# A change to a kernel

A Trainium2 kernel in Tile for eight cores. Each change is traced through the code before it is run; then its result is given, and at the end why.

## The inputs

From the reference program:

~~~python
kernel_name = 'mk_adj_resnorm_d1_adj_r2_a13a8f'
_drawn_inputs = setup_float32
def setup_float32(seed: int=0):
    np.random.seed(seed)
    _w = jnp.asarray
    def _rec_inputs():
        import jax
        import jax.numpy as jnp
        _gk = jax.random.key(0)
        x = -0.0001538 + 1 * jax.random.normal(jax.random.fold_in(_gk, 1), (128, 128, 384), jnp.float32)
        _a = jax.random.bernoulli(jax.random.fold_in(_gk, 2), 0.0625, (128, 128, 128))
        _a = jnp.logical_or(_a, jnp.swapaxes(_a, -1, -2))
        _a = jnp.logical_or(_a, jnp.eye(128, dtype=bool))
        _af = _a.astype(jnp.float32)
        _af = _af * jax.random.uniform(jax.random.fold_in(_gk, 3), (128, 128, 128), jnp.float32, 0.05, 4.42607)
        adj = _af
        return (x, adj)
    x, adj = _rec_inputs()
    def _L0_gnn_setup():
        import jax, jax.numpy as jnp
        import numpy as np
        NUM_HEADS = 12
        HIDDEN = 384
        HEAD = HIDDEN // NUM_HEADS
        SCALE = HIDDEN ** (-0.5)
        key = jax.random.key(0)
        ks = jax.random.split(key, 8)
        B, N = (16, 256)
        std = HIDDEN ** (-0.5)
        return {'x': jax.random.normal(ks[0], (B, N, HIDDEN), dtype=jnp.float32), 'encoding_bias': jax.random.normal(ks[1], (B, N, N), dtype=jnp.float32), 'Wq': jax.random.normal(ks[2], (HIDDEN, HIDDEN), dtype=jnp.float32) * std, 'Wk': jax.random.normal(ks[3], (HIDDEN, HIDDEN), dtype=jnp.float32) * std, 'Wv': jax.random.normal(ks[4], (HIDDEN, HIDDEN), dtype=jnp.float32) * std, 'bv': jax.random.normal(ks[5], (HIDDEN,), dtype=jnp.float32) * 0.01, 'Wo': jax.random.normal(ks[6], (HIDDEN, HIDDEN), dtype=jnp.float32) * std, 'bo': jax.random.normal(ks[7], (HIDDEN,), dtype=jnp.float32) * 0.01}
    _L0_gnn_all = _L0_gnn_setup()
    _L0_gnn_in = {k: v for k, v in _L0_gnn_all.items() if k in ('Wq', 'Wk', 'Wv', 'bv', 'Wo', 'bo')}
    del _L0_gnn_all
    return {'x': x, 'adj': adj, 'L0_gnn_Wq': _L0_gnn_in['Wq'], 'L0_gnn_Wk': _L0_gnn_in['Wk'], 'L0_gnn_Wv': _L0_gnn_in['Wv'], 'L0_gnn_bv': _L0_gnn_in['bv'], 'L0_gnn_Wo': _L0_gnn_in['Wo'], 'L0_gnn_bo': _L0_gnn_in['bo']}
def setup_float32(seed=0):
    import zlib
    import numpy as np
    out = dict(_drawn_inputs(seed))
    spreads = {}
    factors = {'L0_gnn_bv': 5.273, 'L0_gnn_bo': 5.82}
    for name, (base, spread) in spreads.items():
        noise = np.random.default_rng([zlib.crc32(name.encode()), seed]).standard_normal(out[name].shape)
        drawn = base * np.exp(spread * noise) if base else spread * noise
        out[name] = jnp.asarray(drawn.astype(out[name].dtype))
    for name, factor in factors.items():
        out[name] = (out[name] * factor).astype(out[name].dtype)
    return out
def setup_inputs():
    return {k: jnp.asarray(v).astype(jnp.bfloat16) for k, v in setup_float32(0).items()}
~~~

## The kernel

This version passes the check below.

~~~python
from contextlib import ExitStack
from concourse import bass, mybir
from concourse.libnrt import (
    PhysicalAddress,
    get_dma_mask_from_physical,
    logical_to_physical_core_id,
)
from concourse.masks import make_identity
BF = mybir.dt.bfloat16
F32 = mybir.dt.float32
ACT = mybir.ActivationFunctionType
ALU = mybir.AluOpType
ENG = mybir.EngineType
NB = 16
GROUPS = (1, 2, 3, 4, 4, 2)
BUFS = 3
GMAX = max(GROUPS)
NG = len(GROUPS)
START = [sum(GROUPS[:g]) for g in range(NG)]
WHERE = [(g, i) for g in range(NG) for i in range(GROUPS[g])]
H = 12
D = 32
C = 384
N = 128
SCALE = C ** (-0.5)
EPS = 1e-5
CHUNKS = [(1, 0, 128)] * 15 + [(1, 0, 64), (0, 64, 128)]
LAST = [sum(c[0] for c in CHUNKS[: k + 1]) - 1 for k in range(len(CHUNKS))]
ARMS = 256
RLO, RHI, ALIM = 1e-30, 1e15, 30.0
WARM = 6
def input_shard_spec():
    return {}
def _send_plan(arm):
    node = arm.node_id_4 if hasattr(arm, "node_id_4") else arm.pa.node_id
    first = arm.logical - arm.logical % 8
    rank = arm.logical % 8
    src = arm.pa.phys
    dst = logical_to_physical_core_id(first, node & 1, trn_type="TRN2")
    return rank, PhysicalAddress.from_phys(dst), get_dma_mask_from_physical(src % 128, dst)
PRIO = dict(
    xt=-2.87, xe=-2.81, ea=-9.12, qk=-1.46, qe=10.99, pv=0.66,
    ve=8.8, S=-8.65, exp=11.3, P=-0.04, PV=-6.39, on=-12.06,
    pt=-2.65, ot=-2.79, po=-4.15, y=-1.83, sq=15.91, rs=-20.43,
    ln=14.83, xc=-1.12, send=-12.64,
)
SPREAD = 0.89
def _prio(key):
    c = key[0]
    if c == "adc":
        return -10.0
    if c == "chk":
        return 99.0
    if c not in PRIO:
        return {"q": -12.0, "k": -11.0, "v": -3.0, "o": -1.5}.get(key[1] if len(key) > 1 else "", -1.0)
    if c in ("xt", "xe", "ea", "qk", "qe", "pv", "ve"):
        g = key[1]
        if g == 0:
            return -10 + 0.1 * PRIO[c]
        n = GROUPS[g]
        if c in ("xt", "xe", "ea"):
            i = 0.4 * key[2] / n
        elif c in ("qk", "qe"):
            i = 0.4 + 0.4 * ((3 if key[2] == "k" else 0) + key[3]) / 6
        else:
            i = 0.8 + 0.25 * key[2]
        return START[g] + SPREAD * (i - 1) * n + PRIO[c]
    return key[1] + PRIO[c]
class Sched:
    LAT = 0.2
    COLD = 5.6
    LOOK = 0.0
    SLOTS = {"m": 4, "s": 1}
    def __init__(self):
        self.ops, self.end, self.eng_of = {}, {}, {}
    def load(self, key, when):
        self.end[key] = when
        self.eng_of[key] = "-"
    def op(self, key, engs, fn, deps, alloc=(), frees=()):
        self.ops[key] = (engs, fn, deps, _prio(key), list(alloc), list(frees), len(self.ops))
    def run(self):
        readers = {}
        for key, o in self.ops.items():
            for f in o[5]:
                readers.setdefault(f, []).append(key)
        free = {"P": 0.0, "A": 0.0, "D": 0.0, "G": 0.0}
        hist = {"m": [], "s": []}
        left = dict(self.ops)
        out = []
        while left:
            cands = {}
            for key, (engs, fn, deps, prio, alloc, frees, idx) in left.items():
                if any(d not in self.end for d in deps):
                    continue
                slot, ok = 0.0, True
                need = {}
                for pool in alloc:
                    need[pool] = need.get(pool, 0) + 1
                for pool, n in need.items():
                    h = hist[pool]
                    for j in range(n):
                        pos = len(h) + j - self.SLOTS[pool]
                        if pos >= 0:
                            for r in readers[h[pos]]:
                                if r not in self.end:
                                    ok = False
                                else:
                                    slot = max(slot, self.end[r] + self.LAT)
                if not ok:
                    continue
                best = None
                for e, cst in engs.items():
                    t = max(free[e], slot)
                    for d in deps:
                        t = max(t, self.end[d] + (0.0 if self.eng_of[d] == e else self.LAT))
                    if best is None or t + cst < best[0] + best[2]:
                        best = (t, e, cst)
                cands[key] = (best, prio, idx)
            byeng = {}
            for key, (best, prio, idx) in cands.items():
                byeng.setdefault(best[1], []).append((best[0], prio, idx, key, best[2]))
            pick = None
            for e, lst in byeng.items():
                t0 = min(c[0] for c in lst)
                sel = min((c for c in lst if c[0] <= t0 + self.LOOK), key=lambda c: (c[1], c[2]))
                if pick is None or sel[0] < pick[1][0]:
                    pick = (e, sel)
            if pick is None:
                raise RuntimeError("no schedule")
            e, (t, prio, idx, key, cst) = pick
            o = left.pop(key)
            if e == "P" and t < self.COLD:
                cst *= 1.6
            free[e] = t + cst
            self.end[key] = t + cst
            self.eng_of[key] = e
            n = len(o[4])
            for j, pool in enumerate(o[4]):
                hist[pool].append(key if n == 1 else key + (j,))
            out.append((t, len(out), key, e, o[1]))
        out.sort(key=lambda r: (r[0], r[1]))
        self.makespan = max(self.end.values())
        return [(key, e, fn) for _, _, key, e, fn in out]
def kernel(tc, ins, outs):
    nc = tc.nc
    x, adj, out = ins["x"], ins["adj"], outs[0]
    pid = nc.sync.partition_id()
    with ExitStack() as outer:
        cst = outer.enter_context(tc.sbuf_pool(name="cst", bufs=1))
        st = outer.enter_context(ExitStack())
        ldx = st.enter_context(tc.sbuf_pool(name="ldx", bufs=1))
        grp = st.enter_context(tc.sbuf_pool(name="grp", bufs=BUFS))
        wk = st.enter_context(tc.sbuf_pool(name="wk", bufs=2))
        ps_s = st.enter_context(tc.psum_pool(name="ps_s", bufs=1))
        ps_m = st.enter_context(tc.psum_pool(name="ps_m", bufs=4))
        w_nat = {}
        for nm in ("q", "k", "v", "o"):
            w_nat[nm] = cst.tile([128, 3, C], BF, name="wn_" + nm)
        xs = [ldx.tile([128, GROUPS[g], C], BF, name=f"x{g}") for g in range(NG)]
        ads = [ldx.tile([128, GROUPS[g], N], BF, name=f"a{g}") for g in range(NG)]
        def load_w(eng, nm, key, split=False):
            src = ins[key][:, :].rearrange("(a p) c -> p a c", p=128)
            if split:
                for a in range(3):
                    eng.dma_start(out=w_nat[nm][:, a, :], in_=src[:, a, :])
            else:
                eng.dma_start(out=w_nat[nm][:], in_=src)
        def load_g(g):
            nc.sync.dma_start(
                out=xs[g][:], in_=x[bass.ds(pid * NB + START[g], GROUPS[g]), :, :].rearrange("b n c -> n b c")
            )
            nc.sync.dma_start(
                out=ads[g][:], in_=adj[bass.ds(pid * NB + START[g], GROUPS[g]), :, :].rearrange("b n c -> n b c")
            )
        load_w(nc.scalar, "q", "L0_gnn_Wq", True)
        load_g(0)
        load_w(nc.scalar, "k", "L0_gnn_Wk")
        load_w(nc.sync, "v", "L0_gnn_Wv")
        load_w(nc.sync, "o", "L0_gnn_Wo")
        bv = cst.tile([128, 3], BF, name="bv")
        bo = cst.tile([1, C], BF, name="bo")
        nc.sync.dma_start(out=bv[:], in_=ins["L0_gnn_bv"].rearrange("(a p) -> p a", p=128))
        nc.sync.dma_start(out=bo[:], in_=ins["L0_gnn_bo"].rearrange("(o c) -> o c", o=1))
        for g in range(1, NG):
            load_g(g)
        ident = cst.tile([128, 128], BF, name="ident")
        make_identity(nc, ident[:])
        ones1 = cst.tile([1, 128], BF, name="ones1")
        nc.vector.memset(ones1[:], 1.0)
        mhalf = cst.tile([128, 1], F32, name="mhalf")
        nc.vector.memset(mhalf[:], -0.5)
        every = cst.tile([128, 8, NB, C], BF, name="every")
        c0 = cst.tile([128, C], F32, name="c0")
        warm = nc.const_aps.tensor(0.0, [128, 128], F32)
        wT = {nm: cst.tile([128, 3, C], BF, name="wT_" + nm) for nm in "qkvo"}
        vaug = [cst.tile([128, GMAX, H, D + 1], BF, name=f"vaug{i}") for i in range(BUFS)]
        for t in vaug:
            nc.vector.memset(t[:, :, :, D], 1.0)
        rall = cst.tile([128, NB, H], F32, name="rall")
        amax = cst.tile([128, NG], F32, name="amax")
        bad = cst.tile([128, 8, 32], BF, name="bad")
        nc.vector.memset(bad[:], 0.0)
        onesc = cst.tile([128, 1], BF, name="onesc")
        nc.vector.memset(onesc[:], 1.0)
        xT, qT, kT, ea, hold = {}, {}, {}, {}, {}
        def copy(eng, dst, src):
            if eng == "A":
                nc.scalar.copy(dst, src)
            else:
                nc.vector.tensor_copy(dst, src)
        def ps(key, shape, dt):
            hold[key] = ps_m.tile(shape, dt, name="m_" + str(key[0]), tag="m")
            return hold[key]
        def cost_a(n):
            return 0.051 + n * 0.000833
        def cost_d(n):
            return 0.066 + n * 0.00104
        sch = Sched()
        def add_w(nm, *when):
            for oc in range(3):
                sch.load(("w", nm, oc), when[oc % len(when)])
                def tr(eng, oc=oc):
                    p = ps(("wt", nm, oc), [128, 3, 128], BF)
                    for kc in range(3):
                        nc.tensor.transpose(p[:, kc, :], w_nat[nm][:, oc, kc * 128 : (kc + 1) * 128], ident[:])
                def ev(eng, oc=oc):
                    copy(eng, wT[nm][:, :, oc * 128 : (oc + 1) * 128], hold[("wt", nm, oc)][:])
                sch.op(("wt", nm, oc), {"P": 0.2}, tr, [("w", nm, oc)], alloc=["m"])
                sch.op(("we", nm, oc), {"A": 0.37, "D": 0.27}, ev, [("wt", nm, oc)], frees=[("wt", nm, oc)])
        def all_w(nm):
            return [("we", nm, oc) for oc in range(3)]
        def add_c0(when):
            sch.load(("w", "b"), when)
            def mm(eng):
                pc = ps(("c0",), [128, C], F32)
                for c in range(3):
                    nc.tensor.matmul(
                        pc[:],
                        lhsT=bv[:, c : c + 1].to_broadcast([128, 128]),
                        rhs=wT["o"][:, c, :],
                        start=c == 0,
                        stop=False,
                    )
                nc.tensor.matmul(pc[:], lhsT=ones1[:], rhs=bo[:], start=False, stop=True)
            def ev(eng):
                copy(eng, c0[:], hold[("c0",)][:])
            sch.op(("c0",), {"P": 0.8}, mm, all_w("o") + [("w", "b")], alloc=["m"])
            sch.op(("c0e",), {"A": 0.37, "D": 0.47}, ev, [("c0",)], frees=[("c0",)])
        def add_group(g, when):
            n = GROUPS[g]
            sch.load(("x", g), when)
            sch.load(("ad", g), when + 0.2)
            done_g = [("S", b) for b in range(START[g - BUFS], START[g - BUFS + 1])] if g >= BUFS else []
            done_v = [("PV", b) for b in range(START[g - BUFS], START[g - BUFS + 1])] if g >= BUFS else []
            done_x = (
                [("pv", g - BUFS, i) for i in range(GROUPS[g - BUFS])]
                + [("qk", g - BUFS, nm, oc) for nm in "qk" for oc in range(3)]
                if g >= BUFS
                else []
            )
            done_e = [("P", b) for b in range(START[g - BUFS], START[g - BUFS + 1])] if g >= BUFS else []
            def adc(eng):
                nc.vector.tensor_reduce(
                    amax[:, g : g + 1],
                    ads[g][:].rearrange("p b n -> p (b n)"),
                    mybir.AxisListType.X,
                    ALU.max,
                    apply_absolute_value=True,
                )
            sch.op(("adc", g), {"D": 0.08 + 0.135 * n}, adc, [("ad", g)])
            xe = []
            for b0 in range(0, n, 2):
                nb = min(2, n - b0)
                def tr(eng, b0=b0, nb=nb):
                    if g not in xT:
                        xT[g] = grp.tile([128, 3, GMAX * N], BF, name="xT")
                        ea[g] = grp.tile([128, GMAX, N], BF, name="ea")
                    p = ps(("xt", g, b0), [128, 2, 4, 128], BF)
                    for i in range(nb):
                        for kc in range(3):
                            nc.tensor.transpose(
                                p[:, i, kc, :], xs[g][:, b0 + i, kc * 128 : (kc + 1) * 128], ident[:]
                            )
                        nc.tensor.transpose(p[:, i, 3, :], ads[g][:, b0 + i, :], ident[:])
                sch.op(("xt", g, b0), {"P": 0.265 * nb}, tr, [("x", g), ("ad", g)] + done_x + done_e, alloc=["m"])
                for i in range(nb):
                    def ev(eng, b0=b0, i=i):
                        b = b0 + i
                        copy(eng, xT[g][:, :, b * N : (b + 1) * N], hold[("xt", g, b0)][:, i, 0:3, :])
                    sch.op(("xe", g, b0 + i), {"A": 0.37, "D": 0.27}, ev, [("xt", g, b0)], frees=[("xt", g, b0)])
                    xe.append(("xe", g, b0 + i))
                def eaf(eng, b0=b0, nb=nb):
                    nc.scalar.activation(ea[g][:, b0 : b0 + nb, :], hold[("xt", g, b0)][:, 0:nb, 3, :], ACT.Exp)
                sch.op(("ea", g, b0), {"A": 0.16 + 0.05 * nb}, eaf, [("xt", g, b0)], frees=[("xt", g, b0)])
            for nm in "qk":
                tab = qT if nm == "q" else kT
                for oc in range(3):
                    def mm(eng, nm=nm, oc=oc, tab=tab):
                        if g not in tab:
                            tab[g] = grp.tile([128, 3, GMAX * N], BF, name=nm + "T")
                        p = ps(("qk", g, nm, oc), [128, GMAX * N], F32)
                        for kc in range(3):
                            nc.tensor.matmul(
                                p[:, 0 : n * N],
                                lhsT=wT[nm][:, kc, oc * 128 : (oc + 1) * 128],
                                rhs=xT[g][:, kc, 0 : n * N],
                                start=kc == 0,
                                stop=kc == 2,
                            )
                    def ev(eng, nm=nm, oc=oc, tab=tab):
                        copy(eng, tab[g][:, oc, 0 : n * N], hold[("qk", g, nm, oc)][:, 0 : n * N])
                    key = ("qk", g, nm, oc)
                    sch.op(key, {"P": 0.198 * n}, mm, xe + [("we", nm, oc)] + done_g, alloc=["m"])
                    sch.op(
                        ("qe", g, nm, oc),
                        {"A": cost_a(n * N), "D": cost_d(n * N)},
                        ev,
                        [key],
                        frees=[key],
                    )
            for i in range(n):
                def mm(eng, i=i):
                    p = ps(("pv", g, i), [128, C], F32)
                    for kc in range(3):
                        nc.tensor.matmul(
                            p[:],
                            lhsT=xT[g][:, kc, i * N : (i + 1) * N],
                            rhs=wT["v"][:, kc, :],
                            start=kc == 0,
                            stop=kc == 2,
                        )
                def ev(eng, i=i):
                    copy(eng, vaug[g % BUFS][:, i, :, 0:D], hold[("pv", g, i)][:].rearrange("p (h d) -> p h d", d=D))
                key = ("pv", g, i)
                sch.op(key, {"P": 0.59}, mm, [("xe", g, i)] + all_w("v") + done_v, alloc=["m"])
                sch.op(("ve", g, i), {"A": 0.371, "D": 0.465}, ev, [key], frees=[key])
        sl, el, P, xc, onl, otl, yl, sml, rsl = {}, {}, {}, {}, {}, {}, {}, {}, {}
        def add_batch(b):
            g, i = WHERE[b]
            def f_s(eng):
                s = ps_s.tile([128, 4, 512], F32, name="s")
                for c in range(3):
                    for r in range(4):
                        nc.tensor.matmul(
                            s[:, r, c * 128 : (c + 1) * 128],
                            lhsT=kT[g][32 * r : 32 * r + 32, c, i * N : (i + 1) * N],
                            rhs=qT[g][32 * r : 32 * r + 32, c, i * N : (i + 1) * N],
                            start=True,
                            stop=True,
                            tile_position=(32 * r, 0),
                        )
                sl[b] = s
            def f_exp(eng):
                el[b] = wk.tile([128, 4, 3, N], BF, name="e")
                nc.scalar.activation(
                    el[b][:], sl[b][:, :, 0:384].rearrange("p r (c n) -> p r c n", c=3), ACT.Exp, scale=SCALE
                )
            def f_p(eng):
                P[b] = wk.tile([128, 4, 3, N], BF, name="p")
                nc.vector.tensor_tensor(
                    P[b][:].rearrange("p r c n -> p (r c) n"),
                    el[b][:].rearrange("p r c n -> p (r c) n"),
                    ea[g][:, i : i + 1, :].to_broadcast([128, 12, N]),
                    ALU.mult,
                )
            def f_pv(eng):
                o = ps(("o", b), [128, H, D + 1], F32)
                for h in range(H):
                    c, r = divmod(h, 4)
                    nc.tensor.matmul(
                        o[:, h, :], lhsT=P[b][:, r, c, :], rhs=vaug[g % BUFS][:, i, h, :], start=True, stop=True
                    )
            def f_on(eng):
                o = hold[("o", b)]
                nc.vector.reciprocal(rall[:, b, :], o[:, :, D])
                on = wk.tile([128, H, D], BF, name="on")
                nc.vector.tensor_tensor(
                    on[:], o[:, :, 0:D], rall[:, b, :].unsqueeze(2).to_broadcast([128, H, D]), ALU.mult
                )
                onl[b] = on
            def f_pt(eng):
                pt = ps(("pt", b), [128, C], BF)
                onf = onl[b][:].rearrange("p h d -> p (h d)")
                for c in range(3):
                    nc.tensor.transpose(pt[:, c * 128 : (c + 1) * 128], onf[:, c * 128 : (c + 1) * 128], ident[:])
            def f_ot(eng):
                otl[b] = wk.tile([128, 3, N], BF, name="oT")
                copy(eng, otl[b][:], hold[("pt", b)][:].rearrange("p (c n) -> p c n", c=3))
            def f_po(eng):
                po = ps(("po", b), [128, C], F32)
                for c in range(3):
                    nc.tensor.matmul(po[:], lhsT=otl[b][:, c, :], rhs=wT["o"][:, c, :], start=c == 0, stop=c == 2)
            def f_xc(eng):
                xc[b] = wk.tile([128, C], F32, name="xc", bufs=3)
                (nc.gpsimd if eng == "G" else nc.vector).tensor_tensor(xc[b][:], xs[g][:, i, :], c0[:], ALU.add)
            def f_y(eng):
                y = wk.tile([128, C], F32, name="y", bufs=3)
                sm = wk.tile([128, 4], F32, name="sm", bufs=3)
                nc.vector.scalar_tensor_tensor(
                    y[:], hold[("po", b)][:], 1.0, xc[b][:], ALU.mult, ALU.add, accum_out=sm[:, 0:1]
                )
                nc.vector.tensor_scalar(sm[:, 1:2], sm[:, 0:1], -1.0 / C, None, ALU.mult)
                yl[b], sml[b] = y, sm
            def f_sq(eng):
                junk = wk.tile([128, C], BF, name="junk")
                y, sm = yl[b], sml[b]
                if eng == "A":
                    nc.scalar.activation(junk[:], y[:], ACT.Square, bias=sm[:, 1:2], accum_out=sm[:, 2:3])
                else:
                    nc.vector.scalar_tensor_tensor(
                        junk[:], y[:], sm[:, 1:2], y[:], ALU.add, ALU.mult, accum_out=sm[:, 2:3]
                    )
            def f_rs(eng):
                sm = sml[b]
                nc.gpsimd.tensor_scalar(sm[:, 3:4], sm[:, 2:3], 1.0 / C, EPS, ALU.mult, ALU.add)
                rsl[b] = wk.tile([128, 1], F32, name="rs", bufs=3)
                nc.gpsimd.tensor_tensor(rsl[b][:], sm[:, 3:4], mhalf[:], ALU.pow)
            def f_ln(eng):
                e = nc.gpsimd if eng == "G" else nc.vector
                e.tensor_scalar(every[:, 0, b, :], yl[b][:], sml[b][:, 1:2], rsl[b][:], ALU.add, ALU.mult)
            def old(name, n=2):
                return [(name, b - n)] if b >= n else []
            nmd = [("qe", g, nm, oc) for nm in "qk" for oc in range(3)]
            sch.op(("S", b), {"P": 0.37}, f_s, nmd, alloc=["s"])
            sch.op(("exp", b), {"A": 1.33}, f_exp, [("S", b)] + old("P"), frees=[("S", b)])
            sch.op(("P", b), {"D": 0.87}, f_p, [("exp", b), ("ea", g, i - i % 2)] + old("PV"))
            sch.op(("PV", b), {"P": 0.43}, f_pv, [("P", b), ("ve", g, i)], alloc=["m"])
            sch.op(("on", b), {"D": 0.75}, f_on, [("PV", b)] + old("pt"), frees=[("PV", b)])
            sch.op(("pt", b), {"P": 0.2}, f_pt, [("on", b)], alloc=["m"])
            sch.op(("ot", b), {"A": 0.37, "D": 0.27}, f_ot, [("pt", b)] + old("po"), frees=[("pt", b)])
            sch.op(("po", b), {"P": 0.59}, f_po, [("ot", b)] + all_w("o"), alloc=["m"])
            sch.op(("xc", b), {"G": 0.87, "D": 0.48}, f_xc, [("c0e",)] + old("y", 3))
            sch.op(("y", b), {"D": 0.67}, f_y, [("po", b), ("xc", b)] + old("ln", 3), frees=[("po", b)])
            sch.op(("sq", b), {"A": 0.6, "D": 0.6}, f_sq, [("y", b)])
            sch.op(("rs", b), {"G": 0.8}, f_rs, [("sq", b)])
            sch.op(("ln", b), {"G": 0.7, "D": 0.42}, f_ln, [("rs", b)])
            ks = [k for k in range(len(CHUNKS)) if LAST[k] == b]
            if ks:
                sch.op(("send", b), {"G": 0.55 * len(ks)}, lambda eng: [exchange(k) for k in ks], [("ln", q) for q in range(b + 1)])
        def add_check():
            def f(eng):
                rr = rall[:].rearrange("p b h -> p (b h)")
                u = wk.tile([128, NB * H], F32, name="cu")
                cnt = wk.tile([128, 4], F32, name="cnt")
                nc.vector.tensor_scalar(u[:], rr, RLO, RHI, ALU.max, ALU.min)
                nc.vector.scalar_tensor_tensor(u[:], u[:], 1.0, rr, ALU.mult, ALU.is_equal)
                nc.vector.scalar_tensor_tensor(
                    u[:], rr, 1.0 / N, u[:], ALU.not_equal, ALU.mult, accum_out=cnt[:, 0:1]
                )
                nc.vector.tensor_reduce(cnt[:, 1:2], amax[:], mybir.AxisListType.X, ALU.max)
                nc.vector.tensor_scalar(cnt[:, 2:3], cnt[:, 0:1], float(NB * H), None, ALU.is_lt)
                nc.vector.scalar_tensor_tensor(bad[:, 0, 0:1], cnt[:, 1:2], ALIM, cnt[:, 2:3], ALU.is_gt, ALU.max)
            sch.op(("chk",), {"D": 1.5}, f, [("on", b) for b in range(NB)] + [("adc", g) for g in range(NG)])
        cc = st.enter_context(
            tc.collective(
                replica_groups=[list(range(8))],
                shared_outs=[every[:, 1:8, :, :], bad[:, 1:8, :]],
                sems=len(CHUNKS) + 1,
            )
        )
        outv = out[:, :, :].rearrange("(r b) n c -> n r b c", r=8)
        tiny = cst.tile([128, 1], F32, name="tiny")
        nc.vector.memset(tiny[:], 0.0)
        def masks0(arm):
            node = arm.pa.node_id & 1
            first = arm.logical - arm.logical % 8
            dst = arm.pa.phys % 128
            res = []
            for r in range(1, 8):
                src = logical_to_physical_core_id(first + r, node, trn_type="TRN2")
                res.append(bin(get_dma_mask_from_physical(src, dst)).count("1"))
            return res
        def exchange(k):
            nb, p0, p1 = CHUNKS[k]
            b1 = sum(c[0] for c in CHUNKS[: k + 1])
            b0 = b1 - max(nb, 1)
            sem = cc.sems[k]
            for arm in tc.SwitchCoreId([ENG.Pool, ENG.SP], n=ARMS):
                rank, pa, mask = _send_plan(arm)
                if rank == 0:
                    if k == 0:
                        cc.wait_entry_barrier(synchronizes=[tiny[:]])
                    cc.wait_inc(sem, sum(masks0(arm)), acquire=[every[p0:p1, 1:8, b0:b1, :]])
                    for b in range(b0, b1):
                        nc.sync.dma_start(out=outv[p0:p1, :, b, :], in_=every[p0:p1, :, b, :])
                else:
                    cc.remote_dma(
                        every[p0:p1, rank, b0:b1, :],
                        every[p0:p1, 0, b0:b1, :],
                        remote_sem=sem,
                        pid=pa.pnc,
                        routing_id=pa.rid,
                        dma_engine_mask=mask,
                    )
        def exchange_bad():
            sem = cc.sems[len(CHUNKS)]
            for arm in tc.SwitchCoreId([ENG.Pool], n=ARMS):
                rank, pa, mask = _send_plan(arm)
                if rank == 0:
                    cc.wait_inc(sem, sum(masks0(arm)), acquire=[bad[:, 1:8, :]])
                else:
                    cc.remote_dma(
                        bad[:, rank, 0:2],
                        bad[:, 0, 0:2],
                        remote_sem=sem,
                        pid=pa.pnc,
                        routing_id=pa.rid,
                        dma_engine_mask=mask,
                    )
        st.enter_context(tc.manual_schedule(engines={ENG.PE, ENG.Activation, ENG.DVE}))
        pw = ps_m.tile([128, 512], F32, name="pwarm", tag="m")
        for _ in range(WARM):
            nc.tensor.matmul(pw[:, 0:128], lhsT=warm, rhs=warm, start=True, stop=True)
        add_group(0, 4.1)
        add_w("q", 2.4, 2.7, 3.0)
        add_w("k", 3.85)
        add_w("v", 5.2)
        add_w("o", 6.1)
        add_c0(6.3)
        for g in range(1, NG):
            add_group(g, 6.1 + sum(GROUPS[1 : g + 1]) * 0.46)
        for b in range(NB):
            add_batch(b)
        add_check()
        for key, eng, fn in sch.run():
            fn(eng)
        exchange_bad()
        pb = ps_m.tile([1, 8], F32, name="pbad", tag="m")
        nc.tensor.matmul(pb[:], lhsT=onesc[:], rhs=bad[:, :, 0], start=True, stop=True)
        flag = cst.tile([1, 1], mybir.dt.int32, name="flag")
        with nc.allow_low_precision("counts of rows, exact"):
            nc.vector.tensor_reduce(flag[:], pb[:], mybir.AxisListType.X, ALU.add)
        st.close()
        count = nc.values_load(flag[0:1, 0:1], min_val=0, max_val=1024)
        with tc.If(count > 0):
            _exact(tc, ins, out, wT, ident, ones1, mhalf, bo)
def _exact(tc, ins, out, wT, ident, ones1, mhalf, bo):
    nc = tc.nc
    x, adj = ins["x"], ins["adj"]
    AX = mybir.AxisListType.X
    with ExitStack() as st:
        cp = st.enter_context(tc.sbuf_pool(name="xcst", bufs=1))
        sb = st.enter_context(tc.sbuf_pool(name="xsb", bufs=1))
        ps_s = st.enter_context(tc.psum_pool(name="xps_s", bufs=1))
        ps_m = st.enter_context(tc.psum_pool(name="xps_m", bufs=4))
        bvr = cp.tile([1, C], BF, name="bvr")
        nc.sync.dma_start(out=bvr[:], in_=ins["L0_gnn_bv"].rearrange("(o c) -> o c", o=1))
        rows = {}
        for nm, row in (("v", bvr), ("o", bo)):
            p = ps_m.tile([128, C], F32, name="xpb", tag="m")
            nc.tensor.matmul(p[:], lhsT=ones1[:], rhs=row[:], start=True, stop=True)
            rows[nm] = cp.tile([128, C], F32, name="xrow_" + nm)
            nc.vector.tensor_copy(rows[nm][:], p[:])
        with tc.For_i(0, 128, 1) as ib:
            xb = sb.tile([128, C], BF, name="xb")
            ab = sb.tile([128, N], BF, name="ab")
            nc.sync.dma_start(out=xb[:], in_=x[bass.ds(ib, 1), :, :].rearrange("o n c -> n (o c)"))
            nc.sync.dma_start(out=ab[:], in_=adj[bass.ds(ib, 1), :, :].rearrange("o n c -> n (o c)"))
            def transposed(src, name):
                p = ps_m.tile([128, C], BF, name="xpt", tag="m")
                for c in range(3):
                    nc.tensor.transpose(p[:, c * 128 : (c + 1) * 128], src[:, c * 128 : (c + 1) * 128], ident[:])
                t = sb.tile([128, 3, N], BF, name=name)
                nc.vector.tensor_copy(t[:], p[:].rearrange("p (c n) -> p c n", c=3))
                return t
            def project(lhs, nm):
                p = ps_m.tile([128, C], F32, name="xpp", tag="m")
                for kc in range(3):
                    nc.tensor.matmul(p[:], lhsT=lhs[:, kc, :], rhs=wT[nm][:, kc, :], start=kc == 0, stop=kc == 2)
                return p
            xt = transposed(xb, "xt")
            qk = {}
            for nm in "qk":
                p = ps_m.tile([128, 3, N], F32, name="xpq", tag="m")
                for oc in range(3):
                    for kc in range(3):
                        nc.tensor.matmul(
                            p[:, oc, :],
                            lhsT=wT[nm][:, kc, oc * 128 : (oc + 1) * 128],
                            rhs=xt[:, kc, :],
                            start=kc == 0,
                            stop=kc == 2,
                        )
                qk[nm] = sb.tile([128, 3, N], BF, name="x" + nm)
                nc.scalar.copy(qk[nm][:], p[:])
            v = sb.tile([128, C], BF, name="xv")
            nc.vector.tensor_tensor(v[:], project(xt, "v")[:], rows["v"][:], ALU.add)
            s = ps_s.tile([128, 4, 512], F32, name="xs")
            for c in range(3):
                for r in range(4):
                    nc.tensor.matmul(
                        s[:, r, c * 128 : (c + 1) * 128],
                        lhsT=qk["q"][32 * r : 32 * r + 32, c, :],
                        rhs=qk["k"][32 * r : 32 * r + 32, c, :],
                        start=True,
                        stop=True,
                        tile_position=(32 * r, 0),
                    )
            a = sb.tile([128, 12, N], F32, name="xa")
            for r in range(4):
                nc.vector.scalar_tensor_tensor(
                    a[:, 3 * r : 3 * r + 3, :],
                    s[:, r, 0:384].rearrange("p (c n) -> p c n", c=3),
                    SCALE,
                    ab[:].unsqueeze(1).to_broadcast([128, 3, N]),
                    ALU.mult,
                    ALU.add,
                )
            st4 = sb.tile([128, 4, H], F32, name="xst")
            mx, mn, z, t = (st4[:, j, :] for j in range(4))
            nc.vector.tensor_reduce(mx, a[:], AX, ALU.max)
            nc.vector.tensor_reduce(mn, a[:], AX, ALU.min)
            nc.vector.tensor_tensor(a[:], a[:], mx.unsqueeze(2).to_broadcast([128, 12, N]), ALU.subtract)
            nc.scalar.activation(a[:], a[:], ACT.Exp)
            nc.vector.tensor_reduce(z, a[:], AX, ALU.add)
            nc.vector.reciprocal(z, z)
            nc.vector.tensor_scalar(t, mx, 0.0, None, ALU.is_equal)
            nc.vector.scalar_tensor_tensor(t, mn, 0.0, t, ALU.is_equal, ALU.mult)
            nc.vector.tensor_scalar(t, t, -1.0, 1.0, ALU.mult, ALU.add)
            nc.vector.tensor_tensor(z, z, t, ALU.mult)
            pn = sb.tile([128, 12, N], BF, name="xpn")
            nc.vector.tensor_tensor(pn[:], a[:], z.unsqueeze(2).to_broadcast([128, 12, N]), ALU.mult)
            pT = sb.tile([128, 12, N], BF, name="xpT")
            for q in range(3):
                p = ps_m.tile([128, 4, N], BF, name="xpx", tag="m")
                for j in range(4):
                    nc.tensor.transpose(p[:, j, :], pn[:, 4 * q + j, :], ident[:])
                nc.vector.tensor_copy(pT[:, 4 * q : 4 * q + 4, :], p[:])
            o = ps_m.tile([128, H, D], F32, name="xo", tag="m")
            for h in range(H):
                c, r = divmod(h, 4)
                nc.tensor.matmul(
                    o[:, h, :], lhsT=pT[:, 3 * r + c, :], rhs=v[:, h * D : (h + 1) * D], start=True, stop=True
                )
            on = sb.tile([128, C], BF, name="xon")
            nc.vector.tensor_copy(on[:], o[:].rearrange("p h d -> p (h d)"))
            y = sb.tile([128, C], F32, name="xy")
            nc.vector.tensor_tensor(y[:], project(transposed(on, "xot"), "o")[:], rows["o"][:], ALU.add)
            sm = sb.tile([128, 4], F32, name="xsm")
            nc.vector.scalar_tensor_tensor(y[:], y[:], 1.0, xb[:], ALU.mult, ALU.add, accum_out=sm[:, 0:1])
            nc.vector.tensor_scalar(sm[:, 1:2], sm[:, 0:1], -1.0 / C, None, ALU.mult)
            ob = sb.tile([128, C], BF, name="xob")
            nc.scalar.activation(ob[:], y[:], ACT.Square, bias=sm[:, 1:2], accum_out=sm[:, 2:3])
            nc.vector.tensor_scalar(sm[:, 2:3], sm[:, 2:3], 1.0 / C, EPS, ALU.mult, ALU.add)
            nc.gpsimd.tensor_tensor(sm[:, 3:4], sm[:, 2:3], mhalf[:], ALU.pow)
            nc.vector.tensor_scalar(ob[:], y[:], sm[:, 1:2], sm[:, 3:4], ALU.add, ALU.mult)
            nc.sync.dma_start(out=out[bass.ds(ib, 1), :, :].rearrange("o n c -> n (o c)"), in_=ob[:])
~~~

## The check

Each version is built for the chip and then run in the instruction-level simulator with its race detector on. The run must end, and the outputs must be finite and agree with the reference within bounds. A version can fail by a data race, a semaphore race, a deadlock, NaN or inf, wrong values, a read of memory that it has not written, or a refusal by the build. The simulator fills memory that was never written with NaN and refuses most reads of bytes that still belong to an earlier tile. Tile gives a tile its slot at its first write; tiles of one tag take their slots in the order in which the code first writes them, while other ready work may be reordered; a deadlock over slots is found when the kernel is built.

## Change 1, to the kernel above

~~~diff
--- before.py
+++ after.py
@@ -12,7 +12,7 @@
 ALU = mybir.AluOpType
 ENG = mybir.EngineType
 NB = 16
-GROUPS = (1, 2, 3, 4, 4, 2)
+GROUPS = (1, 2, 4, 4, 3, 2)
 BUFS = 3
 GMAX = max(GROUPS)
 NG = len(GROUPS)
@@ -27,7 +27,7 @@
 CHUNKS = [(1, 0, 128)] * 15 + [(1, 0, 64), (0, 64, 128)]
 LAST = [sum(c[0] for c in CHUNKS[: k + 1]) - 1 for k in range(len(CHUNKS))]
 ARMS = 256
-RLO, RHI, ALIM = 1e-30, 1e15, 30.0
+RLO, RHI, ALIM = 1e-30, 1e6, 2500.0
 WARM = 6
 def input_shard_spec():
     return {}
@@ -39,16 +39,19 @@
     dst = logical_to_physical_core_id(first, node & 1, trn_type="TRN2")
     return rank, PhysicalAddress.from_phys(dst), get_dma_mask_from_physical(src % 128, dst)
 PRIO = dict(
-    xt=-2.87, xe=-2.81, ea=-9.12, qk=-1.46, qe=10.99, pv=0.66,
-    ve=8.8, S=-8.65, exp=11.3, P=-0.04, PV=-6.39, on=-12.06,
-    pt=-2.65, ot=-2.79, po=-4.15, y=-1.83, sq=15.91, rs=-20.43,
-    ln=14.83, xc=-1.12, send=-12.64,
+    xt=-3.24, xe=5.5, ea=-2.1, qk=-1.47, qe=21.97, pv=0.73,
+    ve=11.5, S=-16.04, exp=26.82, P=8.09, PV=-13.89, on=-19.2,
+    pt=1.0, ot=-3.51, po=-7.68, y=-3.89, sq=28.14, rs=-33.39,
+    ln=21.52, xc=0.78, send=-32.18,
 )
-SPREAD = 0.89
+SPREAD = 0.86
+FINE = {}
 def _prio(key):
+    return _base(key) + FINE.get("/".join(map(str, key)), 0.0)
+def _base(key):
     c = key[0]
-    if c == "adc":
-        return -10.0
+    if c in ("adc", "adf"):
+        return -10.0 if c == "adc" else 10.0
     if c == "chk":
         return 99.0
     if c not in PRIO:
@@ -68,8 +71,8 @@
     return key[1] + PRIO[c]
 class Sched:
     LAT = 0.2
-    COLD = 5.6
-    LOOK = 0.0
+    COLD, HOT = 5.05, 11.9
+    LOOK = 0.025
     SLOTS = {"m": 4, "s": 1}
     def __init__(self):
         self.ops, self.end, self.eng_of = {}, {}, {}
@@ -83,7 +86,7 @@
         for key, o in self.ops.items():
             for f in o[5]:
                 readers.setdefault(f, []).append(key)
-        free = {"P": 0.0, "A": 0.0, "D": 0.0, "G": 0.0}
+        free = {"P": 2.95, "A": 0.0, "D": 0.0, "G": 0.0}
         hist = {"m": [], "s": []}
         left = dict(self.ops)
         out = []
@@ -131,6 +134,8 @@
             o = left.pop(key)
             if e == "P" and t < self.COLD:
                 cst *= 1.6
+            elif e == "P" and t < self.HOT:
+                cst *= 0.83
             free[e] = t + cst
             self.end[key] = t + cst
             self.eng_of[key] = e
@@ -197,7 +202,8 @@
         for t in vaug:
             nc.vector.memset(t[:, :, :, D], 1.0)
         rall = cst.tile([128, NB, H], F32, name="rall")
-        amax = cst.tile([128, NG], F32, name="amax")
+        asum = cst.tile([128, GMAX * N], BF, name="asum")
+        nc.vector.memset(asum[:], 0.0)
         bad = cst.tile([128, 8, 32], BF, name="bad")
         nc.vector.memset(bad[:], 0.0)
         onesc = cst.tile([128, 1], BF, name="onesc")
@@ -260,14 +266,12 @@
             )
             done_e = [("P", b) for b in range(START[g - BUFS], START[g - BUFS + 1])] if g >= BUFS else []
             def adc(eng):
-                nc.vector.tensor_reduce(
-                    amax[:, g : g + 1],
-                    ads[g][:].rearrange("p b n -> p (b n)"),
-                    mybir.AxisListType.X,
-                    ALU.max,
-                    apply_absolute_value=True,
-                )
-            sch.op(("adc", g), {"D": 0.08 + 0.135 * n}, adc, [("ad", g)])
+                a2 = grp.tile([128, GMAX * N], BF, name="a2", bufs=1)
+                w = n * N
+                af = ads[g][:].rearrange("p b n -> p (b n)")
+                nc.gpsimd.tensor_tensor(a2[:, 0:w], af, af, ALU.mult)
+                nc.gpsimd.tensor_tensor(asum[:, 0:w], asum[:, 0:w], a2[:, 0:w], ALU.add)
+            sch.op(("adc", g), {"G": 0.25 + 0.58 * n}, adc, [("ad", g)])
             xe = []
             for b0 in range(0, n, 2):
                 nb = min(2, n - b0)
@@ -447,10 +451,16 @@
                 nc.vector.scalar_tensor_tensor(
                     u[:], rr, 1.0 / N, u[:], ALU.not_equal, ALU.mult, accum_out=cnt[:, 0:1]
                 )
-                nc.vector.tensor_reduce(cnt[:, 1:2], amax[:], mybir.AxisListType.X, ALU.max)
+                nc.vector.tensor_reduce(cnt[:, 1:2], asum[:, 0:N], mybir.AxisListType.X, ALU.max)
                 nc.vector.tensor_scalar(cnt[:, 2:3], cnt[:, 0:1], float(NB * H), None, ALU.is_lt)
                 nc.vector.scalar_tensor_tensor(bad[:, 0, 0:1], cnt[:, 1:2], ALIM, cnt[:, 2:3], ALU.is_gt, ALU.max)
-            sch.op(("chk",), {"D": 1.5}, f, [("on", b) for b in range(NB)] + [("adc", g) for g in range(NG)])
+            def fold(eng):
+                w = GMAX * N
+                while w > N:
+                    w //= 2
+                    nc.gpsimd.tensor_tensor(asum[:, 0:w], asum[:, 0:w], asum[:, w : 2 * w], ALU.add)
+            sch.op(("adf",), {"G": 1.2}, fold, [("adc", g) for g in range(NG)])
+            sch.op(("chk",), {"D": 1.5}, f, [("sq", NB - 1), ("adf",)])
         cc = st.enter_context(
             tc.collective(
                 replica_groups=[list(range(8))],
~~~

### Trace

1. The diff, hunk by hunk.
- `GROUPS` becomes (1, 2, 4, 4, 3, 2), altering `START`, `WHERE` and the shapes of `xs`, `ads`.
- `RHI` becomes 1e6, `ALIM` 2500.
- `PRIO`, `SPREAD`, an empty `FINE`, and `_prio` split into `_base`, with a key "adf".
- `Sched`: `COLD`, `HOT`, `LOOK` 0.025, PE free from 2.95, a 0.83 cost factor.
- `amax` [128, 6] F32 gives way to `asum` [128, 512] BF, zeroed by DVE.
- `adc` moves from a DVE reduce to two Pool `tensor_tensor`, with tile `a2` (pool `grp`, bufs=1).
- `chk` reads `asum[:, 0:N]`; a Pool op `fold` is added; the dependencies of `chk` become `("sq", 15)` and `("adf",)`.

2. Groups. The sum is 1+2+4+4+3+2 = 16, and `START` = 0, 1, 3, 7, 11, 14. `GMAX` stays 4 and `NG` 6. First: g=0 covers batch 0. Middle: g=3 covers 7..10, and with `BUFS` 3 its `done_*` lists name batch 0. Last: g=5 covers 14, 15 and waits on group 2, batches 3..6. `vaug[g % BUFS]`: g=3 rewrites `vaug[0]` after `("PV", 0)`. For n=3 the pairs are b0=0 (nb=2) and b0=2 (nb=1), and `("ea", g, i - i % 2)` names 0 or 2, both of which exist. Each write to `qT` covers 0:n*N, which is what `f_s` reads. The DMA index `pid * NB + START[g]` ends at 16. Closed.

3. Emission order. Could `LOOK` emit a reader before its producer? Every start satisfies `t = max(t, self.end[d] + ...)`, and all costs are positive, so a dependency has the smaller `t`. On one engine `free[e] = t + cst` makes `t` monotone, and every allocation in "m" and "s" is on "P", so `hist` order equals emission order. A slot is reused only after `self.end[r] + self.LAT` of each listed reader, so the reader is emitted earlier. The cost factors change times only. Closed.

4. Could the greedy pick leave no candidate and raise "no schedule"? `on(b)` needs `pt(b-2)`, and `pt` needs an "m" position. One such stall would need `PV(b)` allocated with three further "m" allocations behind it, all before `pt(b-2)`. `on` has offset -19.2, so DVE takes it early among ops startable within `LOOK`; `pt(b-2)` then needs only `on(b-2)`. Between PVs lies an `exp` of 1.33 on the Activation engine, because "s" has one slot and `S(b+1)` waits for `exp(b)`. That leaves about two batch times for `pt(b-2)`. The priorities do rank `pt` (+1.0) behind `PV`, `S`, `po`, `qk`, so this is not proved by hand, only made unlikely: PE must be busy with other allocations for all that time. It stays a residual risk.

5. Tile rotation in `wk`. `e` waits `P(b-2)`, `p` waits `PV(b-2)`, `on` waits `pt(b-2)`, `oT` waits `po(b-2)`, `xc` waits `y(b-3)`, and `y`, `sm` wait `ln(b-3)`. `rs(b)` follows `y(b)`, hence `ln(b-3)`. These lines are unchanged and are enforced whatever the priorities. Within one kind, offsets are equal and b increases, so the older batch is preferred. Closed.

6. The new Pool operands. `af` is bf16 SBUF, `a2` bf16 SBUF, `asum` bf16 SBUF; no PSUM is touched, which the Trainium skill's GPSIMD page forbids to Pool. Trips: g=0 has w=128, writing `a2[:, 0:128]` and adding to `asum[:, 0:128]`; g=2 has w=512; g=5 has w=256. `a2` is written over 0:w before 0:w is read. `asum` is fully zeroed by `nc.vector.memset(asum[:], 0.0)` before, so columns 256:512 are defined even where small groups never reach them.

7. Pool after Pool. That page warns that consecutive Pool instructions are no barrier between Q7 cores when one reads partitions a different core wrote. Here each lane reads its own partition, and Tile tracks the read of `a2` after its write and emits the semaphores. The one `a2` slot is freed by the add, which needs nothing but `asum`, so the next `adc` cannot be blocked in a cycle. Closed.

8. The fold. w=512: w becomes 256, `asum[0:256] += asum[256:512]`. Then w=128: `asum[0:128] += asum[128:256]`. The loop test 128 > 128 ends it. The output equals in0 exactly and is disjoint from in1, so the overlap is harmless. `chk` reads 0:128, and `fold` waits for all six `adc`. `("adf",)` reaches `_base`, gets 10.0, and never falls to the `key[1]` line. Closed.

9. Values. Per column `asum` adds the squares of 16 batches. Each adjacency value is below 4.43, so the bound is 16 × 19.6 ≈ 314, far under 2500; bf16 rounding cannot cross that. `rall` is the reciprocal of a sum of 128 positive exponentials, far below 1e6 and above 1e-30 for these inputs. So `bad` stays 0 and `_exact` is not taken, unless `1/N` is met exactly in every head of every batch, since the count is tested only against `NB * H`... Correction: the count must reach NB*H for no flag, so a single exact 1/128 would flag. That test is unchanged, and a flagged run still computes the answer in `_exact`.

10. `chk` no longer names every `on`. Are all 16 columns of `rall` written before `f` reads them? `sq(15)` follows `y`, `po`, `ot`, `pt`, `on(15)`, and `on(15)` waits `pt(13)`, hence `on(13)`, then 11, 9, down to 1. For even b, `y(15)` waits `ln(12)`, which gives `on(12)`, 10, ..., 0. Only `on(14)` is not named by the chain. `S(15)` needs the single "s" slot, freed by `exp(14)` if S(14) came first; then `P(14)` follows. `on(14)` has priority -5.2 against -4.2 for `on(15)`, and `PV(14)` precedes `PV(15)` likewise. Before `sq(15)` lie P, PV, on, pt, ot, po, y of batch 15, several microseconds, while `chk` has priority 99. `on(14)` is emitted on DVE long before. Closed by priority rather than by dependency.

11. `cnt` is F32, so the max reduce from bf16 is no low-precision output. `chk` writes `bad[:, 0, 0:1]`, and `exchange_bad` follows it in code. Exchange semaphores and masks are untouched; `send(b)` still waits every `ln` up to b.

12. Space, bytes per partition. `cst`: 9216 + 9216 + 98304 + 9504 + 1536 + 768 + 768 + 512 + 512 + small tiles 160 + `asum` 1024 ≈ 131520. `ldx` 16384. `grp` 3 × 10240 + 1024 = 31744. `wk` 27904. Total 207552, against about 208 KiB. About 5.3 KB remains. PSUM is unchanged: 4 banks `s`, 4 banks `m`.

13. Weighing. Nothing certain fails. The riskiest new access is the read of `rall` in `chk` with `on(14)` unnamed, closed by the scheduler's priority order; next is step 4's slot order. Pool carries more work, but its ordering rests on Tile's dependencies. The forecast is a pass.

Verdict before the run: it passes the check (chance of passing: 84 in 100).

### Result

The version passed the check.

## Why change 1 passed

A near version was refused by the build:

~~~text
AssertionError: tensor_tensor on nc.gpsimd: abs_max with in0 dt.bfloat16, in1 dt.bfloat16 and out dt.bfloat16 has no Pool-engine datapath: with a floating-point out the Pool engine runs only pow, or add, subtract and mult on floating-point inputs (neuron-cc: NCC_IBIR766 "the Pool engine only supports pow/add/subtract/mult for float TensorTensor", or NCC_IXCG966 / NCC_IXCG083 when in0 is a 32- or 64-bit integer); use nc.vector.tensor_tensor
~~~

From that version to this one (the hunks that bear on the fault; one other is left out):

~~~diff
--- before.py
+++ after.py
@@ -28,5 +28,5 @@
 LAST = [sum(c[0] for c in CHUNKS[: k + 1]) - 1 for k in range(len(CHUNKS))]
 ARMS = 256
-RLO, RHI, ALIM = 1e-30, 1e15, 30.0
+RLO, RHI, ALIM = 1e-30, 1e6, 2500.0
 WARM = 6
 def input_shard_spec():
@@ -203,6 +203,6 @@
             nc.vector.memset(t[:, :, :, D], 1.0)
         rall = cst.tile([128, NB, H], F32, name="rall")
-        amax = cst.tile([128, GMAX * N], BF, name="amax")
-        nc.vector.memset(amax[:], 0.0)
+        asum = cst.tile([128, GMAX * N], BF, name="asum")
+        nc.vector.memset(asum[:], 0.0)
         bad = cst.tile([128, 8, 32], BF, name="bad")
         nc.vector.memset(bad[:], 0.0)
@@ -267,8 +267,10 @@
             done_e = [("P", b) for b in range(START[g - BUFS], START[g - BUFS + 1])] if g >= BUFS else []
             def adc(eng):
-                nc.gpsimd.tensor_tensor(
-                    amax[:, 0 : n * N], amax[:, 0 : n * N], ads[g][:].rearrange("p b n -> p (b n)"), ALU.abs_max
-                )
-            sch.op(("adc", g), {"G": 0.12 + 0.29 * n}, adc, [("ad", g)])
+                a2 = grp.tile([128, GMAX * N], BF, name="a2", bufs=1)
+                w = n * N
+                af = ads[g][:].rearrange("p b n -> p (b n)")
+                nc.gpsimd.tensor_tensor(a2[:, 0:w], af, af, ALU.mult)
+                nc.gpsimd.tensor_tensor(asum[:, 0:w], asum[:, 0:w], a2[:, 0:w], ALU.add)
+            sch.op(("adc", g), {"G": 0.25 + 0.58 * n}, adc, [("ad", g)])
             xe = []
             for b0 in range(0, n, 2):
@@ -450,5 +452,5 @@
                     u[:], rr, 1.0 / N, u[:], ALU.not_equal, ALU.mult, accum_out=cnt[:, 0:1]
                 )
-                nc.vector.tensor_reduce(cnt[:, 1:2], amax[:, 0:N], mybir.AxisListType.X, ALU.max)
+                nc.vector.tensor_reduce(cnt[:, 1:2], asum[:, 0:N], mybir.AxisListType.X, ALU.max)
                 nc.vector.tensor_scalar(cnt[:, 2:3], cnt[:, 0:1], float(NB * H), None, ALU.is_lt)
                 nc.vector.scalar_tensor_tensor(bad[:, 0, 0:1], cnt[:, 1:2], ALIM, cnt[:, 2:3], ALU.is_gt, ALU.max)
@@ -457,5 +459,5 @@
                 while w > N:
                     w //= 2
-                    nc.gpsimd.tensor_tensor(amax[:, 0:w], amax[:, 0:w], amax[:, w : 2 * w], ALU.abs_max)
+                    nc.gpsimd.tensor_tensor(asum[:, 0:w], asum[:, 0:w], asum[:, w : 2 * w], ALU.add)
             sch.op(("adf",), {"G": 1.2}, fold, [("adc", g) for g in range(NG)])
             sch.op(("chk",), {"D": 1.5}, f, [("sq", NB - 1), ("adf",)])
~~~

The place where the change could most easily have broken is the move of the adjacency check from VectorE to Pool. The old `adc` took a maximum of absolute values with `nc.vector.tensor_reduce(..., ALU.max, apply_absolute_value=True)`. Pool cannot simply take that over. The message gives the rule: with a floating-point output, Pool's `tensor_tensor` runs only pow, or add, subtract and mult on floating-point inputs.

The near version wrote `ALU.abs_max` on bf16 operands in `adc`, and again in `fold`. The build named abs_max with all three operands bfloat16 and refused it. The passing version replaces both uses: `nc.gpsimd.tensor_tensor(a2[:, 0:w], af, af, ALU.mult)` squares, and the two `ALU.add` lines accumulate and fold.

A sum of squares needs another bound, so `ALIM` becomes 2500.0. Any single |a| above 50 exceeds it. For these inputs an adjacency value is at most 4.4375, the bf16 rounding of 4.42607; a folded cell adds 16 squares of at most about 19.7, about 315 in all before the sums are rounded, so `bad` is not raised by the adjacency. `asum` is zeroed in full before the first add, and `fold` halves 512 to 256 to 128, the width that `chk` reads.

On a chip. No chip run of this version is shown, and a pass in the simulator leaves that open.

The trace in hindsight. The forecast was right. Step 6 covers the deciding place but tests only memory, dtype and ranges; it never tests whether Pool has `ALU.mult` and `ALU.add` on bf16, the rule that decides the near version.

Step 10 holds: no dependency of `chk` leads to `on(14)`. `sq(15)` leads back to `on(15)`, `on(13)` and the earlier odd batches, and through `ln(12)` to the even batches up to 12; with one "s" slot and batch 14 first, only `exp(14)` is forced. The order of `on(14)` before `chk` rests on the scheduler's times and priorities, as the trace says.
One detail of step 9 is false: "Each adjacency value is below 4.43". The inputs are cast to bfloat16, where values close to 4.42607 round to 4.4375, so the bound is about 315 rather than 314. That is still far under 2500, and the step's conclusion stands.

The pass settles step 4: the scheduler found an order.

To carry over. When elementwise work moves from VectorE to Pool, check that Pool has each ALU operation for the operand dtypes: by the build's message, floating-point `tensor_tensor` there allows only pow, add, subtract and mult. If the quantity changes with it, recompute the threshold that it is compared with.
